# A change to a kernel

A Trainium2 kernel in raw Bass. Each change is traced through the code before it is run; then its result is given, and at the end why.

## The inputs

From the reference program:

~~~python
kernel_name = 'mk_metaformer_d2_conv_nchw512_r4_cc1b7e'
~~~

The reference program's inputs, by name, type and shape:

~~~text
x: float32 [2, 128, 64, 64]
L0_conv_w1: float32 [128, 1, 64, 1]
L0_conv_w2: float32 [128, 1, 1, 64]
L0_conv_g1: float32 [128]
L0_conv_b1: float32 [128]
L0_conv_g2: float32 [128]
L0_conv_b2: float32 [128]
L0_conv_lw1: float32 [256, 128]
L0_conv_lb1: float32 [256]
L0_conv_lw2: float32 [128, 256]
L0_conv_lb2: float32 [128]
L0_ffn_Wr: float32 [8, 128]
L0_ffn_br: float32 [8]
L0_ffn_W1: float32 [8, 128, 512]
L0_ffn_b1: float32 [8, 512]
L0_ffn_W2: float32 [8, 512, 128]
L0_ffn_b2: float32 [8, 128]
L1_conv_w1: float32 [8, 128]
L1_conv_b1: float32 [8]
L1_conv_w2: float32 [128, 8]
L1_conv_b2: float32 [128]
L1_ffn_gate_w: float32 [128, 8]
L1_ffn_gate_b: float32 [8]
L1_ffn_w1: float32 [8, 128, 512]
L1_ffn_b1: float32 [8, 512]
L1_ffn_w2: float32 [8, 512, 128]
L1_ffn_b2: float32 [8, 128]
~~~

## The kernel

This version passes the check below. Parts that the changes do not touch are left out, as marked.

~~~python
from contextlib import ExitStack
import numpy as np
import concourse.bass as bass
from concourse import mybir
ALU = mybir.AluOpType
ACT = mybir.ActivationFunctionType
AX = mybir.AxisListType
F32 = mybir.dt.float32
BF16 = mybir.dt.bfloat16
I32 = mybir.dt.int32
U32 = mybir.dt.uint32
P = 128
IMAGES, SIDE = 2, 64
TOKENS = SIDE * SIDE
BLOCKS = TOKENS // P
GROUP = 4
GROUPS = BLOCKS // GROUP
EXPERTS, CHOICES, HIDDEN = 8, 2, 512
CHUNKS = HIDDEN // P
PAIRS = CHOICES * TOKENS
SLOTS = 256
HALVES = SLOTS // P
FULL = -((EXPERTS * P - PAIRS) // SLOTS)
SPLIT = -((2 * FULL - (PAIRS - EXPERTS) // P - EXPERTS) // HALVES)
TILES = FULL + SPLIT
LOADS = FULL + SPLIT * HALVES
EMPTY = 2 * PAIRS
RING = 4
W_RING = 8
QUARTERS = 4
KERNELS = 7
BANDS = 3
SHARED = SIDE * 3 // 4
UNITS = 4
HALF = BLOCKS // 2
BIAS = 2 * HIDDEN
EXPERT = BIAS + CHUNKS + 1
FIRST = 7 * P + 6
LATER = 3 * EXPERTS + 1
ROWS = 4 * P + 1
W_AHEAD = 6
G_AHEAD = 4
G_FIRST = 2
RUNS = [(0, 1), (2, 3)]
BY_SCALAR = [(3, 7), (1, 4, 7)]
BY_VECTOR = sum(GROUPS - len(groups) for groups in BY_SCALAR)
AFTER_UP, AFTER_DOWN = 0.3, 0.6
def mixing(b, read, state, norm, route, slots, rows, invert):
    u = 2 + b
    steps = [(read, "outputs", b, 0, 1, 2, 3)]
    steps += [(state[q], "mix_state", b, q) for q in range(QUARTERS)]
    steps += [(norm, "mix_norm", b, *range(QUARTERS)), (norm, "mix_score", b), (norm + AFTER_UP, "mix_score_out", b)]
    for half in range(2):
        steps += [(route[half], "route_turn", u, half), (route[half], "route_products", u, half)]
    steps += [(slots, "route_slots", u), (slots, "route_exp", u)]
    steps += [(rows[q], "route_rows", u, q) for q in range(QUARTERS)]
    steps += [(invert[i], "route_invert", u, *divmod(i, 2)) for i in range(2 * CHOICES)]
    return steps + [(rows[-1], "route_store", u)]
WHEN = [
# ... lines 60 to 70 left out
    def __init__(self, sem, eng):
        self.sem, self.eng, self.n = sem, eng, 0
    def step(self, ins=None):
        self.n += 1
        if ins is not None:
            ins.then_inc(self.sem, 1)
    def wait(self, back=0):
        self.eng.wait_ge(self.sem, self.n - back)
class Tile:
    def __init__(self, unit, j):
        self.s = unit * TILES + j
        run = next(r for r in RUNS if unit in r)
        self.first, self.last = run[0] * TILES, (run[-1] + 1) * TILES - 1
    def at(self, d=0):
        return divmod(self.s + d, TILES)
    def has(self, d=0):
        return self.first <= self.s + d <= self.last
    def old(self, d):
        return self.s + d >= 0
    def drains(self):
        return self.last <= self.s <= self.last + 1
    def done(self, d=0, per=1, part=None):
        return (self.s + d) * per + (per if part is None else part)
    def slot(self, n, d=0):
        return (self.s + d) % n
    def landed(self, d=0, each=1):
        return ((self.s + d) // RING + 1) * 16 * each
    def parts(self, d=0):
        return HALVES if self.at(d)[1] >= FULL else 1
    def load(self, h=0, d=0):
        unit, at = self.at(d)
        return unit * LOADS + (at if at < FULL else FULL + HALVES * (at - FULL) + h)
def columns(t, d=0):
    n = t.parts(d)
    return [(h, slice(h * SLOTS // n, (h + 1) * SLOTS // n)) for h in range(n)]
def tile_of_load(n):
    unit, i = divmod(n, LOADS)
    return unit * TILES + (i if i < FULL else FULL + (i - FULL) // HALVES)
def tile_steps(unit, step, between):
    extra = 2 * ends_run(unit)
    def insert(at):
        if round(at, 1) in between:
            between[round(at, 1)]()
    for j in range(TILES + extra):
        insert(j)
        step(Tile(unit, j), lambda part, j=j: insert(j + part))
    if extra:
        insert(TILES + extra)
def begins_run(u):
    return any(u == r[0] for r in RUNS)
def ends_run(u):
    return any(u == r[-1] for r in RUNS)
def plan(u, **work):
    found = {}
    for at, name, *args in WHEN[u]:
        if name in work:
            at = round(at, 1)
            before = found.get(at)
            found[at] = (lambda before=before, f=work[name], args=args: (before and before(), f(*args)))
    return found
def build(nc, x, x_tokens, experts, first, later, rows, out):
    with ExitStack() as ctx:
        def sb(name, shape, dt=F32):
            return ctx.enter_context(nc.sbuf_tensor(name, shape, dt))
        def ps(name, shape, dt=F32):
            return ctx.enter_context(nc.psum_tensor(name, shape, dt))
        def sem(name):
            return ctx.enter_context(nc.semaphore(name))
        xn_rows = [nc.dram_tensor(f"xn_rows{u}", [TOKENS, P], F32).ap() for u in range(UNITS)]
        y_rows = [nc.dram_tensor(f"y_rows{u}", [PAIRS, P], F32).ap() for u in range(UNITS)]
# ... lines 141 to 144 left out
        work_tok = [w[:].rearrange("p (t c) -> p t c", t=BLOCKS) for w in work]
        ident = sb("ident", [P, P])
        ones = sb("ones", [P, P], BF16)
        before = sb("before", [P, P], BF16)
        lane = sb("lane", [P, P, GROUP], BF16)
        block_no = sb("block_no", [P, TILES * HALVES, GROUP], BF16)
        seat_no = sb("seat_no", [P, LOADS])
        unit_step = sb("unit_step", [P, 2 * EXPERTS])
# ... lines 153 to 203 left out
        gamma, beta, lb1 = [shared[:, 7 * P + 2 * i:7 * P + 2 * i + 2] for i in range(3)]
        lines = shared[:, 12 * P:14 * P].rearrange("p (k b s) -> p k b s", k=2, b=IMAGES)
        hot_blocks = sb("hot_blocks", [P, TILES * HALVES * BLOCKS])
        first_stats = hot_blocks[:, 0:12 * BLOCKS].rearrange("p (t s) -> p t s", s=6)
        first_mean, first_var, first_tmp, first_rstd, first_shift = [
            hot_blocks[:, (12 + 2 * i) * BLOCKS:(14 + 2 * i) * BLOCKS] for i in range(5)]
        place_b = sb("place_b", [P, 2, CHOICES, BLOCKS], BF16)
        tile_e = sb("tile_e", [P, 2, LOADS])
        rows_f = sb("rows_f", [P, 2, TILES * HALVES])
        tile_expert = [sb(f"tile_expert{i}", [P, LOADS], I32) for i in range(2)]
        tile_rows = [sb(f"tile_rows{i}", [P, TILES, 2, HALVES], U32) for i in range(2)]
        gap_parts = sb("gap_parts", [P, GROUPS])
        gap = sb("gap", [P, 1])
        mix_h = sb("mix_h", [EXPERTS, 1])
        mix_s = sb("mix_s", [P, 4])
        mix_hot = sb("mix_hot", [P, 3, KERNELS])
        xg = sb("xg", [P, RING, HALVES, P])
        xT = sb("xT", [P, 2, SLOTS])
        expert = sb("expert", [P, W_RING, EXPERT])
        hT = sb("hT", [P, 2, CHUNKS, SLOTS])
        yT = sb("yT", [P, 2, SLOTS])
        yr = sb("yr", [P, RING, HALVES, P])
        by_row = [m.rearrange("p (h w) -> p h w", h=SIDE)
                  for m in (work[2][:], expert[:].rearrange("p w e -> p (w e)")[:, 0:TOKENS])]
        def one_hots(u, k):
            lanes = shared if k == 0 else hT if u == 0 else work[1]
            blocks = hot_blocks if k == 0 else work[2]
            if lanes is hT:
                lanes = hT[:].rearrange("p a c s -> p (a c s)")
            return (lanes[:, 0:P * BLOCKS // 2].bitcast(BF16).rearrange("p (g q t) -> p g q t", g=GROUPS, t=GROUP),
                    blocks[:, 0:TILES * HALVES * BLOCKS].bitcast(BF16)
                    .rearrange("p (g a q t) -> p g a q t", a=2, g=GROUPS, t=GROUP))
        xT_ps = ps("xT_ps", [P, 512])
        h_ps = [ps(f"h_ps{i}", [P, 2, SLOTS]) for i in range(2)]
        yT_ps = ps("yT_ps", [P, 512])
        yr_ps = ps("yr_ps", [P, 4, P])
        turn_ps = ps("turn_ps", [P, 2, 512])
        acc_ps = ps("acc_ps", [P, 512])
        s_par = sem("params_loaded")
        s_first = sem("gate_parameters_loaded")
        s_x = [sem(f"image{b}_loaded") for b in range(IMAGES)]
        s_x_tok = [[sem(f"image{b}_tokens{q}_loaded") for q in range(QUARTERS)] for b in range(IMAGES)]
        s_const = sem("constants_made")
        s_own = sem("vector_steps")
        s_turned = sem("turn_bank_filled")
        s_freed = [sem(f"turn_bank{i}_freed") for i in range(2)]
        s_acc = sem("acc_bank_filled")
        s_acc_free = sem("acc_bank_freed")
        s_ready = sem("vector_result_for_tensor")
        s_ln_act = sem("group_normalised_by_scalar")
        s_ln = sem("normalised_group_for_tensor")
        s_state = sem("state_for_tensor")
        s_exp_in = sem("exp_input_ready")
        s_exp = sem("exp_done")
# ... lines 258 to 265 left out
        s_hot_used = sem("one_hots_used")
        s_gath = [sem(f"gathered{i}") for i in range(RING)]
        s_w = [sem(f"weights_loaded{i}") for i in range(W_RING)]
        s_xt_ps = sem("x_turned")
        s_xt_sb = sem("x_turned_copied")
        s_h_ps = sem("hidden_made")
        s_h_sb = sem("hidden_activated")
        s_y_ps = sem("expert_out_made")
        s_y_sb = sem("expert_out_copied")
        s_yr_ps = sem("out_rows_turned")
        s_yr_sb = sem("out_rows_copied")
        s_scat = [sem(f"scattered{i}") for i in range(RING)]
        s_buf = sem("work_buffers_free")
        s_y_in = [[sem(f"outputs{u}_piece{q}_loaded") for q in range(GROUPS if u == UNITS - 1 else QUARTERS)]
                  for u in range(UNITS)]
        s_shared = sem("last_outputs_times_shares")
        s_done = sem("output_stored")
        PARAMETERS = 2
        IDENT, CONSTS = 2, 18
        BANKS = (1 + 2 * GROUPS + 3) + UNITS * (GROUPS + 2) + IMAGES * (2 * GROUPS + 2)
        def quarter(q):
            return slice(q * BLOCKS // QUARTERS, (q + 1) * BLOCKS // QUARTERS)
        def pieces(u):
            return GROUPS if u == UNITS - 1 else QUARTERS
        def piece(u, q):
            return slice(q * BLOCKS // pieces(u), (q + 1) * BLOCKS // pieces(u))
        def combined(u):
            return BY_VECTOR + 2 * IMAGES * GROUPS + (u - IMAGES) * GROUPS
        def groups_of(*quarters):
            return [g for q in quarters for g in range(q * GROUPS // QUARTERS, (q + 1) * GROUPS // QUARTERS)]
        def banks_read(eng, n):
            for i in range(2):
                eng.wait_ge(s_freed[i], (n + 1 - i) // 2 + 1)
        block = ctx.enter_context(nc.Block())
        @block.sync
        def _(sp):
            loads = [0]
            def load_weights(upto):
                while loads[0] < upto:
# ... lines 305 to 307 left out
                    if i == 0:
                        sp.wait_ge(s_experts, unit + 1)
                    if n >= W_RING:
                        sp.wait_ge(s_y_sb, tile_of_load(n - W_RING) + 1)
                    e = sp.value_load(tile_expert[b][0:1, bass.ds(i, 1)], min_val=0, max_val=EXPERTS - 1)
                    w = n % W_RING
                    sp.dma_start(expert[:, w, :], experts[layer, bass.ds(e, 1)].rearrange("a p n -> (a p) n")) \
                        .then_inc(s_w[w], 16)
                    loads[0] += 1
            def store_normalised(u):
                for q in range(QUARTERS):
                    sp.wait_ge(s_xn, u * QUARTERS + q + 1)
                    sp.dma_start(xn_rows[u].rearrange("(p t) c -> p t c", t=BLOCKS)[:, quarter(q), :],
                                 work_tok[0][:, quarter(q), :]).then_inc(s_xn_st[u], 16)
            def load_outputs(u, *quarters):
                if quarters[0] == 0:
                    last = Tile(u, TILES - 1)
                    for d in range(RING):
                        sp.wait_ge(s_scat[last.slot(RING, -d)], last.landed(-d, HALVES))
                    sp.wait_ge(s_buf, u + 1)
                for q in quarters:
                    for k in range(CHOICES):
                        sp.dma_start(work_tok[1 + k][:, piece(u, q), :],
                                     y_rows[u].rearrange("(k p t) c -> k p t c", k=CHOICES, t=BLOCKS)[k][:, piece(u, q), :]) \
                            .then_inc(s_y_in[u][q], 16)
            def store_image(b):
                u = UNITS - IMAGES + b
                for q in range(pieces(u)):
                    sp.wait_ge(s_ln, combined(u) + (q + 1) * GROUPS // pieces(u))
                    sp.dma_start(out[b][:, piece(u, q), :], tok[b][:, piece(u, q), :]).then_inc(s_done, 16)
            def weights(u):
                end = LOADS * (next(r[-1] for r in RUNS if u in r) + 1)
                def step(t, mid):
                    if t.has():
                        load_weights(min(end, t.load(t.parts() - 1) + 1 + W_AHEAD))
                tile_steps(u, step, plan(u, route_store=store_normalised, outputs=load_outputs, last_store=store_image))
            sp.dma_start(par[:], later).then_inc(s_par, 16)
            sp.dma_start(par_e[:], rows).then_inc(s_par, 16)
            for b in range(IMAGES):
                for q in range(QUARTERS):
                    sp.dma_start(tok[b][:, quarter(q), :], x_tokens[b][:, quarter(q), :]).then_inc(s_x_tok[b][q], 16)
            sp.dma_start(shared[:, 0:FIRST], first).then_inc(s_first, 16)
            for b in range(IMAGES):
                sp.dma_start(state[b][:], x[b].rearrange("c h w -> c (h w)")).then_inc(s_x[b], 16)
# ... lines 352 to 356 left out
        def _(pool):
            big = dict(allow_small_or_imprecise_dtypes=True)
            pool.memset(ident[:], 0.0).then_inc(s_const, 1)
            pool.wait_ge(s_const, 1)
            pool.affine_select(out=ident[:], in_=ident[:], compare_op=ALU.not_equal, fill=1.0, base=0,
                               pattern=[[-1, P]], channel_multiplier=1).then_inc(s_const, 1)
            pool.memset(ones[:], 1.0).then_inc(s_const, 1)
# ... lines 364 to 373 left out
            pool.iota(lane[:], [[1, P], [0, GROUP]], base=0, channel_multiplier=0, **big).then_inc(s_const, 1)
            pool.iota(block_no[:], [[1, TILES * HALVES], [0, GROUP]], base=0, channel_multiplier=0, **big).then_inc(s_const, 1)
            pool.iota(seat_no[:, 0:FULL], [[HALVES, FULL]], base=0, channel_multiplier=0, **big).then_inc(s_const, 1)
            pool.iota(seat_no[:, FULL:LOADS], [[1, LOADS - FULL]], base=HALVES * FULL, channel_multiplier=0, **big) \
                .then_inc(s_const, 1)
            pool.memset(unit_step[:], 1.0).then_inc(s_const, 1)
# ... lines 380 to 383 left out
            def gather(t, d):
                s = t.slot(RING, d)
                unit, at = t.at(d)
                if t.old(d - RING):
                    pool.wait_ge(s_xt_ps, t.done(d - RING))
                for h in range(HALVES):
                    pool.indirect_dma_start(xg[:, s, h, :], None, xn_rows[unit],
                                            bass.IndirectOffsetOnAxis(ap=tile_rows[unit % 2][:, at, 0, h:h + 1], axis=0)) \
                        .then_inc(s_gath[s], 16)
            def scatter(t, d):
                s = t.slot(RING, d)
                unit, at = t.at(d)
                pool.wait_ge(s_yr_sb, t.done(d))
                for h in range(HALVES):
                    pool.indirect_dma_start(y_rows[unit],
                                            bass.IndirectOffsetOnAxis(ap=tile_rows[unit % 2][:, at, 1, h:h + 1], axis=0),
                                            yr[:, s, h, :], None, bounds_check=PAIRS - 1, oob_is_err=False) \
                        .then_inc(s_scat[s], 16)
            def begin(u, ahead):
                pool.wait_ge(s_rows, u + 1)
                pool.wait_ge(s_xn_st[u], 16 * QUARTERS)
                for d in ahead:
                    gather(Tile(u, 0), d)
            for u in range(UNITS):
# ... lines 408 to 412 left out
                def step(t, mid):
                    if t.has(G_AHEAD):
                        if t.at(G_AHEAD) == (u + 1, 0):
                            pool.wait_ge(s_rows, u + 2)
                            pool.wait_ge(s_xn_st[u + 1], 16 * QUARTERS)
                        gather(t, G_AHEAD)
                    if t.s == t.last + 1 and u + 1 < UNITS:
                        begin(u + 1, range(G_FIRST))
                    if t.has(-2):
                        scatter(t, -2)
                tile_steps(u, step, plan(u))
        @block.scalar
        def _(act):
            turned = Count(s_turned, act)
            def next_bank():
                s = turned.n % 2
                turned.step()
                turned.wait()
                return s, turn_ps[:, s, :]
            def to_tokens(b, *parts):
                for g in [g for part in parts for g in range(part * GROUPS // 2, (part + 1) * GROUPS // 2)]:
                    s, bank = next_bank()
                    act.activation(tok[b][:, g * GROUP:(g + 1) * GROUP, :], bank.rearrange("p (t c) -> p t c", t=GROUP),
                                   ACT.Copy).then_inc(s_freed[s], 1)
            def copy_group(dst, g, sums=None):
                s, bank = next_bank()
                more = {} if sums is None else dict(accum_out=sums[:, g:g + 1])
                act.activation(dst[:, g * 512:(g + 1) * 512], bank, ACT.Copy, **more).then_inc(s_freed[s], 1)
            def to_channels(dst, *parts, sums=None):
                for g in groups_of(*parts):
                    copy_group(dst, g, sums)
            def copy_x(t, d):
                act.wait_ge(s_xt_ps, t.done(d))
                if t.old(d - 2):
                    act.wait_ge(s_h_ps, t.done(d - 2, 2))
                act.activation(xT[:, t.slot(2, d), :], xT_ps[:, 0:SLOTS], ACT.Copy).then_inc(s_xt_sb, 1)
            def activate(t):
                s = t.slot(2)
                unit, at = t.at()
                if t.old(-2):
                    act.wait_ge(s_y_ps, t.done(-2))
                func = ACT.Gelu if unit // IMAGES else ACT.Gelu_apprx_tanh
                for c in range(CHUNKS):
                    if c % 2 == 0:
                        act.wait_ge(s_h_ps, t.done(0, 2, c // 2 + 1))
                    for h, cols in columns(t):
                        ins = act.activation(hT[:, s, c, cols], h_ps[c // 2][:, c % 2, cols], func,
                                             bias=expert[:, t.load(h) % W_RING, BIAS + c:BIAS + c + 1])
                    if c % 2:
                        ins.then_inc(s_h_sb, 1)
            def copy_y(t, d):
                s = t.slot(2, d)
                act.wait_ge(s_y_ps, t.done(d))
                if t.old(d - 2):
                    act.wait_ge(s_yr_ps, t.done(d - 2))
                for h, cols in columns(t, d):
                    ins = act.activation(yT[:, s, cols], yT_ps[:, cols], ACT.Identity,
                                         bias=expert[:, t.load(h, d) % W_RING, EXPERT - 1:EXPERT])
                ins.then_inc(s_y_sb, 1)
            def copy_rows(t, d):
                s = t.slot(RING, d)
                if t.old(d - RING):
                    act.wait_ge(s_scat[s], t.landed(d - RING, HALVES))
                act.wait_ge(s_yr_ps, t.done(d))
                act.activation(yr[:, s, :, :], yr_ps[:, 0:HALVES, :], ACT.Copy).then_inc(s_yr_sb, 1)
            def route_exp(u):
                act.wait_ge(s_exp_in, 2 + u)
                act.activation(prob[:], za[:], ACT.Exp).then_inc(s_exp, 1)
                turned.n += 2
            def route_turn(u, *parts):
                to_tokens(u % IMAGES, *parts)
            def route_rows(u, *parts):
                if parts[0] == 0:
                    if u:
                        act.wait_ge(s_xn_st[u - 1], 16 * QUARTERS)
                    act.wait_ge(s_stats, u + 2)
                for part in parts:
                    for t in range(BLOCKS)[quarter(part)]:
                        ins = act.activation(work_tok[0][:, t, :], tok[u % IMAGES][:, t, :], ACT.Identity,
                                             bias=shift[:, t:t + 1], scale=rstd[:, t:t + 1])
                    ins.then_inc(s_xn, 1)
            def mix_state(b, *parts):
                to_channels(state[b], *parts)
            def mix_norm(b, *parts):
                to_channels(work[1], *parts, sums=gap_parts)
            def mix_score(b):
                turned.n += 2
            def last_products():
                u = UNITS - 1
                for q in range(pieces(u)):
                    act.wait_ge(s_y_in[u][q], 16 * CHOICES)
                    for t in range(BLOCKS)[piece(u, q)]:
                        ins = act.activation(work_tok[CHOICES][:, t, :], work_tok[CHOICES][:, t, :], ACT.Copy,
                                             scale=share[u % IMAGES][:, CHOICES - 1, t:t + 1])
                    ins.then_inc(s_shared, 1)
            def tiles(u):
                if begins_run(u):
                    copy_x(Tile(u, 0), 0)
                def step(t, mid):
                    if t.has(1):
                        copy_x(t, 1)
                    if t.has(0):
                        activate(t)
                    mid(AFTER_UP)
                    if t.has(-1):
                        copy_y(t, -1)
                    mid(AFTER_DOWN)
                    if t.has(-2) and t.s <= t.last:
                        copy_rows(t, -2)
                    if t.drains():
                        copy_rows(t, -1)
                tile_steps(u, step, plan(u, route_turn=route_turn, route_exp=route_exp, mix_state=mix_state, mix_norm=mix_norm,
                                              route_rows=route_rows, mix_score=mix_score))
            turned.n += 1
            act.wait_ge(s_stats, 1)
            for b in range(IMAGES):
                for g in BY_SCALAR[b]:
                    for t in range(g * GROUP, (g + 1) * GROUP):
                        i = b * BLOCKS + t
                        ins = act.activation(tok[b][:, t, :], tok[b][:, t, :], ACT.Identity,
                                             bias=first_shift[:, i:i + 1], scale=first_rstd[:, i:i + 1])
                    ins.then_inc(s_ln_act, 1)
                for g in range(GROUPS):
                    copy_group(work[b], g)
            turned.n += 2
            act.wait_ge(s_exp_in, 1)
            act.activation(soft[:, 0, :], turn_ps[0:IMAGES, (turned.n - 1) % 2, 0:P], ACT.Exp, bias=soft_s[:, 1:2],
                           accum_out=soft_s[:, 2:3]).then_inc(s_exp, 1)
            turned.n += 1
# ... lines 542 to 549 left out
        def _(pe):
            used = [0]
            def use():
                n = used[0]
                used[0] += 1
                pe.wait_ge(s_freed[n % 2], n // 2 + 1)
                return turn_ps[:, n % 2, :]
            def turn_blocks(source, group, to_tokens=True):
                bank = use()
                for k in range(GROUP):
                    t = group * GROUP + k
                    mm = pe.transpose(bank[:, k * P:(k + 1) * P], source(t), ident[:])
                mm.then_inc(s_turned, 1)
            def channel(b):
                return lambda t: state[b][:, t * P:(t + 1) * P]
            def route_turn(u, *parts):
                for part in parts:
                    pe.wait_ge(s_state, 2 * u + 1 + part)
                    for g in range(part * GROUPS // 2, (part + 1) * GROUPS // 2):
                        turn_blocks(channel(u % IMAGES), g)
            def route_products(u, *parts):
                layer, b = divmod(u, IMAGES)
                if parts[0] == 0:
                    pe.wait_ge(s_acc_free, 2 * u + 1)
                for t in [t for part in parts for t in range(part * BLOCKS // 2, (part + 1) * BLOCKS // 2)]:
                    mm = pe.matmul(acc_ps[:, t * EXPERTS:(t + 1) * EXPERTS], channel(b)(t), routerT[:, layer, :],
                                   start=True, stop=True)
                if parts[-1] == 1:
                    mm.then_inc(s_acc, 1)
            def route_slots(u):
                wait_ready()
                for lhs in (before, ones):
                    bank = use()
                    pe.matmul(bank[:, 0:EXPERTS * BLOCKS], lhs[:], chosen_any[:].rearrange("p e t -> p (e t)"),
                              start=True, stop=True).then_inc(s_turned, 1)
            def route_invert(u, k, half):
                pe.wait_ge(s_acc_free, 2 * u + 2)
                n = TILES * HALVES
                pe.wait_ge(s_hot, (u * CHOICES + k) * 2 + half + 1)
                hot_lane, hot_block = one_hots(u, k)
                for t in range(half * HALF, (half + 1) * HALF):
                    mm = pe.matmul(acc_ps[:, 0:2 * n], hot_lane[:, t // GROUP, :, t % GROUP],
                                   hot_block[:, t // GROUP, :, :, t % GROUP]
                                   .rearrange("p a q -> p (a q)"), start=(k == 0 and t == 0),
                                   stop=(k == CHOICES - 1 and t == BLOCKS - 1))
                mm.then_inc(s_hot_used, 1)
            ready = [0]
            def wait_ready():
                ready[0] += 1
                pe.wait_ge(s_ready, ready[0])
            def turn_x(t, d):
                pe.wait_ge(s_gath[t.slot(RING, d)], t.landed(d, HALVES))
                if t.old(d - 1):
                    pe.wait_ge(s_xt_sb, t.done(d - 1))
                for h in range(HALVES):
                    mm = pe.transpose(xT_ps[:, h * P:(h + 1) * P], xg[:, t.slot(RING, d), h, :], ident[:])
                mm.then_inc(s_xt_ps, 1)
            def up(t):
                pe.wait_ge(s_xt_sb, t.done())
                for h in range(t.parts()):
                    pe.wait_ge(s_w[t.load(h) % W_RING], (t.load(h) // W_RING + 1) * 16)
                for c in range(CHUNKS):
                    if c % 2 == 0 and t.old(-1):
                        pe.wait_ge(s_h_sb, t.done(-1, 2, c // 2 + 1))
                    for h, cols in columns(t):
                        mm = pe.matmul(h_ps[c // 2][:, c % 2, cols], expert[:, t.load(h) % W_RING, c * P:(c + 1) * P],
                                       xT[:, t.slot(2), cols], start=True, stop=True)
                    if c % 2:
                        mm.then_inc(s_h_ps, 1)
            def down(t, d):
                s = t.slot(2, d)
                if t.old(d - 1):
                    pe.wait_ge(s_y_sb, t.done(d - 1))
                for h, cols in columns(t, d):
                    for c in range(CHUNKS):
                        if c % 2 == 0 and h == 0:
                            pe.wait_ge(s_h_sb, t.done(d, 2, c // 2 + 1))
                        mm = pe.matmul(yT_ps[:, cols], expert[:, t.load(h, d) % W_RING, HIDDEN + c * P:HIDDEN + (c + 1) * P],
                                       hT[:, s, c, cols], start=(c == 0), stop=(c == CHUNKS - 1))
                mm.then_inc(s_y_ps, 1)
            def turn_y(t, d):
                s = t.slot(2, d)
                pe.wait_ge(s_y_sb, t.done(d))
                if t.old(d - 1):
                    pe.wait_ge(s_yr_sb, t.done(d - 1))
                for h in range(HALVES):
                    mm = pe.transpose(yr_ps[:, h, :], yT[:, s, h * P:(h + 1) * P], ident[:])
                mm.then_inc(s_yr_ps, 1)
            def mix_state(b, *parts):
                turn_back(lambda t: tok[b][:, t, :], groups_of(*parts))
            def mix_norm(b, *parts):
                turn_back(lambda t: work_tok[0][:, t, :], groups_of(*parts))
            def mix_score(b):
                wait_ready()
                bank = use()
                pe.matmul(bank[0:EXPERTS, 0:1], mix_w1T, gap[:], start=True, stop=True).then_inc(s_turned, 1)
            def mix_score_out(b):
                wait_ready()
                bank = use()
                pe.matmul(bank[:, 0:1], mix_w2T, mix_h[:], start=True, stop=True).then_inc(s_turned, 1)
            def tiles(u):
                if begins_run(u):
                    turn_x(Tile(u, 0), 0)
                def step(t, mid):
                    if t.has(1):
                        turn_x(t, 1)
                    if t.has(0):
                        up(t)
                    mid(AFTER_UP)
                    if t.has(-1):
                        down(t, -1)
                    mid(AFTER_DOWN)
                    if t.has(-2) and t.s <= t.last:
                        turn_y(t, -2)
                    if t.drains():
                        turn_y(t, -1)
                tile_steps(u, step, plan(u, route_turn=route_turn, route_products=route_products,
                                             route_slots=route_slots,
                                             route_invert=route_invert, mix_state=mix_state, mix_norm=mix_norm, mix_score=mix_score,
                                             mix_score_out=mix_score_out))
            ln = [0]
            def turn_back(source, groups=range(GROUPS)):
                for g in groups:
                    ln[0] += 1
                    pe.wait_ge(s_ln, ln[0])
                    turn_blocks(source, g)
# ... lines 676 to 678 left out
            for layer in range(2):
                mm = pe.transpose(bank[:, layer * EXPERTS:(layer + 1) * EXPERTS], router[:, layer, :],
                                  ident[0:EXPERTS, 0:EXPERTS])
            mm.then_inc(s_turned, 1)
            by_scalar = [0]
            def turn_first(b):
                for g in range(GROUPS):
                    if g in BY_SCALAR[b]:
                        by_scalar[0] += 1
                        pe.wait_ge(s_ln_act, by_scalar[0])
                    else:
                        ln[0] += 1
                        pe.wait_ge(s_ln, ln[0])
                    turn_blocks(lambda t: tok[b][:, t, :], g)
            turn_first(0)
            turn_first(1)
            chunk = TOKENS // GROUPS
            def add_slabs(bank, slab):
                for g in range(GROUPS):
                    mm = pe.matmul(bank, ident[:], slab(g), start=(g == 0), stop=(g == GROUPS - 1))
                mm.then_inc(s_sum, 1)
            pe.wait_ge(s_mul, 1)
            add_slabs(h_ps[0][:].rearrange("p a s -> p (a s)"), lambda g: tok_flat[0][:, g * chunk:(g + 1) * chunk])
            pe.wait_ge(s_mul, 2)
            add_slabs(yT_ps[:].rearrange("p (h w) -> p h w", h=SIDE),
                      lambda g: by_row[0][:, :, g * SIDE // GROUPS:(g + 1) * SIDE // GROUPS])
            pe.wait_ge(s_mul, 3)
            add_slabs(h_ps[1][:].rearrange("p a s -> p (a s)"), lambda g: tok_flat[1][:, g * chunk:(g + 1) * chunk])
            pe.wait_ge(s_const, CONSTS)
            pe.wait_ge(s_first, 16)
            wait_ready()
            bank = use()
            for j in range(2):
                for k in range(IMAGES):
                    mm = pe.matmul(bank[:, j * IMAGES:(j + 1) * IMAGES], lw1[:, k, j * P:(j + 1) * P], dots_in[:, k, :],
                                   start=(k == 0), stop=(k == IMAGES - 1))
            mm.then_inc(s_turned, 1)
            wait_ready()
            bank = use()
            pe.matmul(bank[0:IMAGES, 0:P], unit_step[0:1, 0:IMAGES], gate_b2, start=True, stop=False)
            for j in range(2):
                mm = pe.matmul(bank[0:IMAGES, 0:P], hid[:, j, :], lw2T[:, j, :], start=False, stop=(j == 1))
            mm.then_inc(s_turned, 1)
            wait_ready()
            bank = use()
            pe.transpose(bank[:, 0:IMAGES], soft[:, 1, :], ident[0:IMAGES, 0:IMAGES]).then_inc(s_turned, 1)
            route_turn(0, 0, 1)
            route_products(0, 0, 1)
# ... lines 727 to 733 left out
        def _(dve):
# ... lines 735 to 737 left out
            def op(ins):
                own.step(ins)
                own.wait()
            def read():
                bank = turned.n % 2
                turned.step()
                turned.wait()
                return turn_ps[:, bank, :]
            def rsqrt(v, y, tmp):
                op(dve.tensor_scalar(tmp.bitcast(I32), v.bitcast(I32), 1, None, ALU.logical_shift_right))
                op(dve.tensor_scalar(y.bitcast(I32), tmp.bitcast(I32), -1.0, float(0x5F3759DF), ALU.mult, ALU.add))
                for _ in range(3):
                    op(dve.tensor_tensor(tmp, y, y, ALU.mult))
                    op(dve.scalar_tensor_tensor(tmp, tmp, -0.5, v, ALU.mult, ALU.mult))
                    op(dve.scalar_tensor_tensor(y, tmp, 1.5, y, ALU.add, ALU.mult))
            def moments(st, n, m, v, tmp, eps):
                op(dve.tensor_tensor(tmp, st[:, :, 1], st[:, :, 4], ALU.subtract))
                op(dve.tensor_tensor(m, st[:, :, 1], st[:, :, 4], ALU.add))
                op(dve.tensor_scalar(m, m, 0.5, None, ALU.mult))
                op(dve.scalar_tensor_tensor(tmp, tmp, 0.25, tmp, ALU.mult, ALU.mult))
                op(dve.tensor_tensor(v, st[:, :, 2], st[:, :, 5], ALU.add))
                op(dve.scalar_tensor_tensor(v, v, 1.0 / (2 * n), tmp, ALU.mult, ALU.add))
                op(dve.tensor_scalar(v, v, eps, None, ALU.add))
            def token_stats(eps, to=rstd):
                moments(stats[:], P // 2, mean[:], var[:], tmp_s[:], eps)
                rsqrt(var[:], to[:], tmp_s[:])
            def set_shift(to=shift, scale=rstd):
                op(dve.scalar_tensor_tensor(to[:], mean[:], -1.0, scale[:], ALU.mult, ALU.mult))
                dve.sem_inc(s_stats, 1)
            def to_tokens(b):
                for g in range(GROUPS):
                    s = turned.n % 2
                    turned.step()
                    dve.wait_ge(s_freed[s], (turned.n - 1) // 2 + 2)
                    for t in range(g * GROUP, (g + 1) * GROUP):
                        ins = dve.bn_stats(stats[:, t, :], tok[b][:, t, :])
                op(ins)
            def to_channels(groups=GROUPS):
                turned.n += groups
                banks_read(dve, turned.n)
            def normalise(src, dst):
                for g in range(GROUPS):
                    for t in range(g * GROUP, (g + 1) * GROUP):
                        ins = dve.tensor_scalar(dst[:, t, :], src[:, t, :], mean[:, t:t + 1], rstd[:, t:t + 1],
                                                ALU.subtract, ALU.mult)
                    groups.step(ins)
            def bc(ap, shape):
                return ap.to_broadcast(shape)
# ... lines 786 to 788 left out
            def parameters():
                dve.wait_ge(s_par, 16 * PARAMETERS)
                op(dve.tensor_reduce(router_sum[:], router, AX.X, ALU.add))
                op(dve.tensor_scalar(router_sum[:], router_sum[:], -1.0 / P, None, ALU.mult))
                dve.tensor_scalar(router[:, 0, :], router[:, 0, :], router_sum[:, 0:1], None, ALU.add)
                dve.tensor_scalar(router[:, 1, :], router[:, 1, :], router_sum[:, 1:2], None, ALU.add).then_inc(s_ready, 1)
                bank = read()
                dve.tensor_copy(routerT[:].rearrange("p l e -> p (l e)"), bank[:, 0:2 * EXPERTS]).then_inc(s_freed[(turned.n - 1) % 2], 1)
# ... lines 797 to 807 left out
            for b in range(IMAGES):
                for g in range(GROUPS):
                    if g in BY_SCALAR[b]:
                        continue
                    for t in range(g * GROUP, (g + 1) * GROUP):
                        i = b * BLOCKS + t
                        ins = dve.tensor_scalar(tok[b][:, t, :], tok[b][:, t, :], first_mean[:, i:i + 1],
                                                first_rstd[:, i:i + 1], ALU.subtract, ALU.mult)
                    groups.step(ins)
            dve.wait_ge(s_first, 16)
            for b in range(IMAGES):
                turned.n += GROUPS
                banks_read(dve, turned.n)
                img, by_h = (m.rearrange("p (h w) -> p h w", h=SIDE) for m in (work[b][:], tok_flat[b]))
                dve.tensor_tensor(by_h, img, bc(conv_w[:, 0, :].unsqueeze(2), [P, SIDE, SIDE]), ALU.mult).then_inc(s_mul, 1)
                ins = dve.tensor_tensor(by_row[b], img, bc(conv_w[:, 1, :].unsqueeze(1), [P, SIDE, SIDE]), ALU.mult)
                if b == 0:
                    ins.then_inc(s_mul, 1)
                else:
                    op(ins)
            op(dve.tensor_reduce(lines[:, 1, 1, :], by_row[1], AX.X, ALU.add))
            summed = ((lines[:, 0, 0, :], h_ps[0][:].rearrange("p a (h w) -> p w (a h)", w=SIDE)),
                      (lines[:, 1, 0, :], yT_ps[:].rearrange("p (h w) -> p h w", h=SIDE)),
                      (lines[:, 0, 1, :], h_ps[1][:].rearrange("p a (h w) -> p w (a h)", w=SIDE)))
            for n, (line, slab) in enumerate(summed):
                dve.wait_ge(s_sum, n + 1)
                op(dve.tensor_reduce(line, slab, AX.X, ALU.add))
            for k in range(2):
                op(dve.bn_stats(stats[:, k, :], lines[:, k, :, :].rearrange("p b s -> p (b s)")))
            moments(stats[:, 0:2, :], SIDE, mean[:, 0:2], var[:, 0:2], tmp_s[:, 0:2], 1e-5)
            rsqrt(var[:, 0:2], rstd[:, 0:2], tmp_s[:, 0:2])
            op(dve.tensor_tensor(line_mul[:], gamma, rstd[:, 0:2], ALU.mult))
            op(dve.tensor_tensor(line_add[:], mean[:, 0:2], line_mul[:], ALU.mult))
            op(dve.tensor_tensor(line_add[:], beta, line_add[:], ALU.subtract))
            for k in range(2):
                line = lines[:, k, :, :].rearrange("p b s -> p (b s)")
                op(dve.tensor_scalar(line, line, line_mul[:, k:k + 1], line_add[:, k:k + 1], ALU.mult, ALU.add))
                op(dve.tensor_scalar(line, line, 0.0, None, ALU.max))
            op(dve.tensor_tensor(lines[:, 0, :, :], lines[:, 0, :, :], lines[:, 1, :, :], ALU.mult))
            op(dve.tensor_reduce(dots[:], lines[:, 0, :, :], AX.X, ALU.add))
            dve.wait_ge(s_const, CONSTS)
            by_half = [P, IMAGES, IMAGES]
# ... lines 850 to 867 left out
            def halves():
                for q in range(2):
                    yield slice(q * TOKENS // 2, (q + 1) * TOKENS // 2)
            def add_gated(b):
                dve.wait_ge(s_x[b], 16)
                for half in halves():
                    dve.scalar_tensor_tensor(state[b][:, half], work[b][:, half], gate[:, b:b + 1],
                                             state[b][:, half], ALU.mult, ALU.add).then_inc(s_state, 1)
            def one_hot(k):
                op(dve.tensor_reduce(top[:, 1, :], zb[:], AX.X, ALU.max))
                op(dve.tensor_tensor(chosen[:, k, :, :].rearrange("p e t -> p t e"), zb[:],
                                     bc(top[:, 1, :].unsqueeze(2), [P, BLOCKS, EXPERTS]), ALU.is_equal))
            def route(u):
# ... lines 881 to 898 left out
                one_hot(0)
                first = chosen[:, 0, :, :].rearrange("p e t -> p t e")
                op(dve.scalar_tensor_tensor(z[:], first, -3.0e38, z[:], ALU.mult, ALU.add))
                op(dve.tensor_reduce(top[:, 1, :], z[:], AX.X, ALU.max))
                op(dve.tensor_tensor(zb[:], z[:], bc(top[:, 1, :].unsqueeze(2), full), ALU.is_ge))
# ... lines 904 to 916 left out
                op(dve.tensor_scalar(n_tiles_i[:], counts, float(P - 1), None, ALU.add))
                op(dve.tensor_scalar(n_tiles_i[:], n_tiles_i[:], SLOTS.bit_length() - 1, None, ALU.logical_shift_right))
                op(dve.tensor_scalar(whole, n_tiles_i[:], float(HALVES), None, ALU.mult))
                op(dve.tensor_scalar(seat_thr[:, 0, :], whole, float(P), None, ALU.mult))
                op(dve.tensor_tensor(single, seat_thr[:, 0, :], counts, ALU.is_lt))
# ... lines 922 to 935 left out
                def tile_experts():
                    shape = [P, LOADS, 2 * EXPERTS]
                    first = TILES * HALVES * BLOCKS
                    tile_cmp = work[2][:, first:first + LOADS * 2 * EXPERTS].rearrange("p (j e) -> p j e", j=LOADS)
                    op(dve.tensor_tensor(tile_cmp, bc(seats[:, 1, :].unsqueeze(1), shape),
                                         bc(seat_no[:].unsqueeze(2), shape), ALU.is_le))
                    op(dve.tensor_reduce(tile_e[:, 0, :], tile_cmp, AX.X, ALU.add))
                    op(dve.tensor_scalar(tile_e[:, 1, :], tile_e[:, 0, :], float(EXPERTS), -float(EXPERTS), ALU.is_ge, ALU.mult))
                    op(dve.tensor_tensor(tile_e[:, 0, :], tile_e[:, 0, :], tile_e[:, 1, :], ALU.add))
                    op(dve.tensor_scalar(tile_e[:, 0, :], tile_e[:, 0, :], float(EXPERTS - 1), None, ALU.min))
                    op(dve.tensor_copy(tile_expert[hot][:], tile_e[:, 0, :]))
                    dve.sem_inc(s_experts, 1)
# ... lines 948 to 954 left out
                op(dve.tensor_copy(place_b[:], place_i[:, 1:3, :, :]))
                n = TILES * HALVES
                for k in range(CHOICES):
                    hot_lane, hot_block = one_hots(u, k)
                    for half in range(2):
                        gs = slice(half * GROUPS // 2, (half + 1) * GROUPS // 2)
                        def by_group(row):
                            return row.rearrange("p (g t) -> p g t", t=GROUP)[:, gs, :].unsqueeze(2)
                        lanes, blocks = [P, GROUPS // 2, P, GROUP], [P, GROUPS // 2, n, GROUP]
                        dve.tensor_tensor(hot_lane[:, gs, :, :], bc(lane[:].unsqueeze(1), lanes),
                                          bc(by_group(place_b[:, 0, k, :]), lanes), ALU.is_equal)
# ... lines 966 to 1037 left out
                def bands(low, high, n=BANDS):
                    edges = [low + i * (high - low) // n for i in range(n + 1)]
                    return [slice(a, b) for a, b in zip(edges, edges[1:])]
                def grow_across(low=0, high=SIDE, n=BANDS):
                    for r in bands(low, high, n):
                        dve.tensor_tensor(across[:, r, 1:last], pool_in[:, r, 0:edge], pool_in[:, r, 2:SIDE], ALU.max)
                    op(dve.tensor_copy(across[:, low:high, 0:SIDE:last], pool_in[:, low:high, 1:last:edge - 1]))
                def grow_down(low=0, high=SIDE, n=BANDS):
                    for r in bands(max(low, 1), min(high, last), n):
                        ins = dve.tensor_tensor(pool_in[:, r, :], across[:, r.start - 1:r.stop - 1, :],
                                                across[:, r.start + 1:r.stop + 1, :], ALU.max)
                    rows = slice(0 if low == 0 else last, SIDE if high == SIDE else 1, last)
                    inner = slice(1 if low == 0 else edge, last if high == SIDE else 2, edge - 1)
                    op(dve.tensor_copy(pool_in[:, rows, :], across[:, inner, :]))
                def with_centre(to):
                    for r in bands(0, SIDE):
                        ins = dve.tensor_tensor(to[:, r, :], across[:, r, :], pool_in[:, r, :], ALU.max)
                    op(ins)
                def add_weighted(k, low=0, high=SIDE, n=BANDS):
                    for r in bands(low, high, n):
                        part = slice(r.start * SIDE, r.stop * SIDE)
                        ins = dve.scalar_tensor_tensor(state[b][:, part], work[1][:, part], mix_hot[:, 0, k:k + 1],
                                                       state[b][:, part], ALU.mult, ALU.add)
                    return ins
# ... lines 1062 to 1105 left out
LAYERS = [("L0_ffn_W1", "L0_ffn_b1", "L0_ffn_W2", "L0_ffn_b2"), ("L1_ffn_w1", "L1_ffn_b1", "L1_ffn_w2", "L1_ffn_b2")]
def laid_out(inputs):
# ... lines 1108 to 1116 left out
    first = np.concatenate([np.concatenate([lw1, lw1]).reshape(P, 4 * P), lw2T, a["L0_conv_w1"].reshape(P, SIDE),
                            a["L0_conv_w2"].reshape(P, SIDE), a["L0_conv_g1"][:, None], a["L0_conv_g2"][:, None],
                            a["L0_conv_b1"][:, None], a["L0_conv_b2"][:, None], a["L0_conv_lb1"].reshape(2, P).T], axis=1)
    later = np.concatenate([np.tile(a["L0_ffn_br"][None], (P, 1)), np.tile(a["L1_ffn_gate_b"][None], (P, 1)),
                            a["L1_conv_w1"].T, a["L1_conv_b2"][:, None]], axis=1)
    rows = np.concatenate([a["L0_ffn_Wr"], a["L1_ffn_gate_w"].T, a["L1_conv_w2"].T, a["L1_conv_b1"][:, None],
                           np.tile(a["L0_conv_lb2"][None], (EXPERTS, 1))], axis=1)
    x_tokens = a["x"].reshape(IMAGES, P, BLOCKS, P).transpose(0, 3, 2, 1)
    return dict(x=a["x"], x_tokens=x_tokens, experts=experts, first=first, later=later, rows=rows)
def kernel(**inputs):
# ... lines 1127 to 1130 left out
    for name, a in laid_out(inputs).items():
        a = np.ascontiguousarray(a)
        arrays[f"in_{name}"] = a
        args[name] = nc.dram_tensor(f"in_{name}", a.shape, mybir.dt.from_np(a.dtype), kind="ExternalInput").ap()
    out = nc.dram_tensor("out_0", (IMAGES, P, BLOCKS, P), F32, kind="ExternalOutput").ap()
# ... lines 1136 to 1140 left out
~~~

## The check

Each version is built for the chip and then run in the instruction-level simulator with its race detector on. The run must end, and the outputs must be finite and agree with the reference within bounds. A version can fail by a data race, a semaphore race, a deadlock, NaN or inf, wrong values, a read of memory that it has not written, or a refusal by the build. The simulator fills memory that was never written with NaN and refuses most reads of bytes that still belong to an earlier tile.

## Change 1, to the kernel above

~~~diff
--- before.py
+++ after.py
@@ -233,10 +233,11 @@
             return (lanes[:, 0:P * BLOCKS // 2].bitcast(BF16).rearrange("p (g q t) -> p g q t", g=GROUPS, t=GROUP),
                     blocks[:, 0:TILES * HALVES * BLOCKS].bitcast(BF16)
                     .rearrange("p (g a q t) -> p g a q t", a=2, g=GROUPS, t=GROUP))
-        xT_ps = ps("xT_ps", [P, 512])
+        turned_ps = ps("turned_ps", [P, 2, SLOTS])
+        xT_ps = turned_ps[:, 0, :]
+        yr_ps = turned_ps[:, 1, :].rearrange("p (h c) -> p h c", h=HALVES)
         h_ps = [ps(f"h_ps{i}", [P, 2, SLOTS]) for i in range(2)]
-        yT_ps = ps("yT_ps", [P, 512])
-        yr_ps = ps("yr_ps", [P, 4, P])
+        yT_ps = [ps(f"yT_ps{i}", [P, 512]) for i in range(2)]
         turn_ps = ps("turn_ps", [P, 2, 512])
         acc_ps = ps("acc_ps", [P, 512])
         s_par = sem("params_loaded")
@@ -466,7 +467,7 @@
                 if t.old(d - 2):
                     act.wait_ge(s_yr_ps, t.done(d - 2))
                 for h, cols in columns(t, d):
-                    ins = act.activation(yT[:, s, cols], yT_ps[:, cols], ACT.Identity,
+                    ins = act.activation(yT[:, s, cols], yT_ps[s][:, cols], ACT.Identity,
                                          bias=expert[:, t.load(h, d) % W_RING, EXPERT - 1:EXPERT])
                 ins.then_inc(s_y_sb, 1)
             def copy_rows(t, d):
@@ -509,10 +510,10 @@
                 if begins_run(u):
                     copy_x(Tile(u, 0), 0)
                 def step(t, mid):
+                    if t.has(0):
+                        activate(t)
                     if t.has(1):
                         copy_x(t, 1)
-                    if t.has(0):
-                        activate(t)
                     mid(AFTER_UP)
                     if t.has(-1):
                         copy_y(t, -1)
@@ -601,6 +602,9 @@
                 pe.wait_ge(s_gath[t.slot(RING, d)], t.landed(d, HALVES))
                 if t.old(d - 1):
                     pe.wait_ge(s_xt_sb, t.done(d - 1))
+                rows = -1 if t.s + d == t.first else d - 4
+                if t.old(rows):
+                    pe.wait_ge(s_yr_sb, t.done(rows))
                 for h in range(HALVES):
                     mm = pe.transpose(xT_ps[:, h * P:(h + 1) * P], xg[:, t.slot(RING, d), h, :], ident[:])
                 mm.then_inc(s_xt_ps, 1)
@@ -618,13 +622,13 @@
                         mm.then_inc(s_h_ps, 1)
             def down(t, d):
                 s = t.slot(2, d)
-                if t.old(d - 1):
-                    pe.wait_ge(s_y_sb, t.done(d - 1))
+                if t.old(d - 2):
+                    pe.wait_ge(s_y_sb, t.done(d - 2))
                 for h, cols in columns(t, d):
                     for c in range(CHUNKS):
                         if c % 2 == 0 and h == 0:
                             pe.wait_ge(s_h_sb, t.done(d, 2, c // 2 + 1))
-                        mm = pe.matmul(yT_ps[:, cols], expert[:, t.load(h, d) % W_RING, HIDDEN + c * P:HIDDEN + (c + 1) * P],
+                        mm = pe.matmul(yT_ps[s][:, cols], expert[:, t.load(h, d) % W_RING, HIDDEN + c * P:HIDDEN + (c + 1) * P],
                                        hT[:, s, c, cols], start=(c == 0), stop=(c == CHUNKS - 1))
                 mm.then_inc(s_y_ps, 1)
             def turn_y(t, d):
@@ -632,6 +636,7 @@
                 pe.wait_ge(s_y_sb, t.done(d))
                 if t.old(d - 1):
                     pe.wait_ge(s_yr_sb, t.done(d - 1))
+                pe.wait_ge(s_xt_sb, min(t.s + 1, t.last) + 1)
                 for h in range(HALVES):
                     mm = pe.transpose(yr_ps[:, h, :], yT[:, s, h * P:(h + 1) * P], ident[:])
                 mm.then_inc(s_yr_ps, 1)
@@ -651,10 +656,10 @@
                 if begins_run(u):
                     turn_x(Tile(u, 0), 0)
                 def step(t, mid):
+                    if t.has(0):
+                        up(t)
                     if t.has(1):
                         turn_x(t, 1)
-                    if t.has(0):
-                        up(t)
                     mid(AFTER_UP)
                     if t.has(-1):
                         down(t, -1)
@@ -700,7 +705,7 @@
             pe.wait_ge(s_mul, 1)
             add_slabs(h_ps[0][:].rearrange("p a s -> p (a s)"), lambda g: tok_flat[0][:, g * chunk:(g + 1) * chunk])
             pe.wait_ge(s_mul, 2)
-            add_slabs(yT_ps[:].rearrange("p (h w) -> p h w", h=SIDE),
+            add_slabs(yT_ps[0][:].rearrange("p (h w) -> p h w", h=SIDE),
                       lambda g: by_row[0][:, :, g * SIDE // GROUPS:(g + 1) * SIDE // GROUPS])
             pe.wait_ge(s_mul, 3)
             add_slabs(h_ps[1][:].rearrange("p a s -> p (a s)"), lambda g: tok_flat[1][:, g * chunk:(g + 1) * chunk])
@@ -827,7 +832,7 @@
                     op(ins)
             op(dve.tensor_reduce(lines[:, 1, 1, :], by_row[1], AX.X, ALU.add))
             summed = ((lines[:, 0, 0, :], h_ps[0][:].rearrange("p a (h w) -> p w (a h)", w=SIDE)),
-                      (lines[:, 1, 0, :], yT_ps[:].rearrange("p (h w) -> p h w", h=SIDE)),
+                      (lines[:, 1, 0, :], yT_ps[0][:].rearrange("p (h w) -> p h w", h=SIDE)),
                       (lines[:, 0, 1, :], h_ps[1][:].rearrange("p a (h w) -> p w (a h)", w=SIDE)))
             for n, (line, slab) in enumerate(summed):
                 dve.wait_ge(s_sum, n + 1)
~~~

### Trace

1. The hunks in order.
   - Allocation: `turned_ps [P, 2, SLOTS]` replaces `xT_ps` and `yr_ps`, which become views of its two halves. `yT_ps` becomes two banks.
   - `copy_y` reads `yT_ps[s]`.
   - ACT `step`: `activate` now precedes `copy_x`.
   - `turn_x`: extra wait on `s_yr_sb`.
   - `down`: waits `s_y_sb` for d-2 instead of d-1 and writes `yT_ps[s]`.
   - `turn_y`: extra wait on `s_xt_sb`.
   - PE `step`: `up` now precedes `turn_x`.
   - `add_slabs` and `summed` use `yT_ps[0]`.

2. Space and shapes. With HALVES = 2 and SLOTS = 256, `turned_ps` is 2 x 256 x 4 = 2048 B, one bank. Banks before: xT 1, h 2, yT 1, yr 1, turn 2, acc 1 = 8. After: turned 1, h 2, yT 2, turn 2, acc 1 = 8, which is exactly the PSUM of a partition. `xT_ps[:, 0:SLOTS]` covers 256 columns of half 0. `yr_ps[:, 0:HALVES, :]` is [P, 2, 128], matching `yr[:, s, :, :]`. Indexing a view again is what `bank[:, k * P:(k + 1) * P]` already does on `turn_ps[:, s, :]`. All PSUM outputs are fp32 and each TensorE write stays in one bank.

3. Numbers for the loops. FULL = 28, SPLIT = -((56 - 63 - 8) // 2) = 8, TILES = 36, LOADS = 44. The runs cover tiles 0..71 and 72..143. The last unit of a run has two extra steps.

4. Can a PE write to `turned_ps` meet an ACT read of the other half? The Trainium skill's PSUM page says that two engines in one bank and quadrant collide even on disjoint columns, so every pair needs an order. There are two such pairs beyond the old ones: `turn_x` against `copy_rows`, and `turn_y` against `copy_x`.

5. `turn_x` against `copy_rows`. In step s, `turn_x(t, 1)` writes tile s+1, with `rows = d - 4` = -3, so it waits `s_yr_sb` >= s-2, meaning rows of tile s-3 are copied. The latest earlier `turn_y` on PE is in step s-1, for tile s-3.
   - s = 0, 1, 2: `t.old(-3)` is false, and no `turn_y` has been issued before step 2's own, which follows its `turn_x`.
   - s = 3: waits for 1; `turn_y` of tile 0 was in step 2, and `copy_rows` of tile 0 makes 1.
   - s = 40: waits for 38, that is tiles 0..37; step 39 turned tile 37.
   - s = 70: writes tile 71, waits for 68; step 69 turned tile 67.
   
   The wait reaches the latest outstanding reader on every trip.

6. Does the start of the second run escape, since the drain turns extra tiles? Step 71 turns y tiles 69 and 70, step 72 (last+1) turns 71. `turn_x(Tile(2, 0), 0)` has t.s + d = 72 = `t.first`, so rows = -1 and the wait is `s_yr_sb` >= 72, all tiles 0..71. Step 72 of the new run then transposes tile 73 with rows = -3 (>= 70), already covered, and no new `turn_y` is issued until step 74. Before that `turn_y`, in step 74, `turn_x` of tile 75 waits >= 72. The special case covers the drain.

7. `turn_y` against `copy_x`. In step s the latest `turn_x` is tile s+1, and the wait is `min(t.s + 1, t.last) + 1` = s+2 on `s_xt_sb`.
   - s = 2: waits 4, the copies of tiles 0..3; tile 3 is the one just turned.
   - s = 40: waits 42, tiles 0..41.
   - s = 71 and 72: waits 72, tiles 0..71, the last of the run.
   
   ACT's next `copy_x` needs a later `turn_x`, and that one waits as in step 5, so a read cannot start beside this `turn_y`. Two turns in step 71 (69, then 70) are separated by `s_yr_sb` done(d - 1): tile 70 waits 70, tiles 0..69 copied.

8. Do the cleared written-bits of a shared bank matter? Each transpose stands alone, and a flag clears bits while data stays, so the other half's values survive. Moreover each half is read before the other half is next written. `yT_ps` groups run to completion in one `cols` range before the second range starts, and only `down` writes a given bank there during the tiles.

9. The weaker `down` wait. Tile s-1 writes bank (s-1) % 2, last used by tile s-3, and `t.old(d - 2)` waits `s_y_sb` >= s-2, the copy of tile s-3. At s = 1 (tile 0) and s = 2 (tile 1) there is nothing older; at s = 3 (tile 2) it waits 1; at s = 72 (tile 71) it waits 70. `copy_y` indexes `yT_ps[s]` with the same `t.slot(2, d)`. A concurrent `copy_y` of tile s-2 is in the other bank. Anything else that relied on the old wait? `hT` reuse is guarded by `s_y_ps` in `activate`, `yT` reuse by `s_yr_ps`, and weight slots by `s_y_sb` in the printed part of `load_weights`. None needs the dropped wait.

10. Can the new orders and waits deadlock? In step s, PE issues up(s), turn_x(s+1), down(s-1), turn_y(s-2); ACT issues activate(s), copy_x(s+1), copy_y(s-1), copy_rows(s-2).
    - up(s) needs copy_x(s), from ACT step s-1, or from the copy before the run at its first tile; it needs the `s_h_sb` of activate(s-1).
    - activate(s) needs up(s) and down(s-2), earlier on PE.
    - turn_x(s+1) needs copy_x(s) and copy_rows(s-3), both from ACT step s-1 or before.
    - copy_x(s+1) needs turn_x(s+1) and up(s-1).
    - down(s-1) needs activate(s-1); copy_y(s-1) needs down(s-1) and turn_y(s-3).
    - turn_y(s-2) needs copy_x(s+1), already ahead of copy_y on ACT, and copy_y(s-2).
    
    Every edge goes to an earlier item, so no cycle appears.

11. Pool and SP side of that question. copy_rows(s-3) needs the scatter of tile s-7, which Pool issues in step s-5 after gathering s-1; turn_x(s+1) needs the gather of s+1, later on Pool in any case. At a unit change gathers wait on `s_rows`; PE and ACT already had turn_x(s+1) and copy_x(s+1) ahead of the same `mid` insertions, and moving `up` and `activate` earlier removes their dependence on that gather. The seam adds no edge there.

12. `xT` after the swap: copy_x(s+1) writes slot (s+1) % 2, last read by up(s-1), and waits `s_h_ps` >= 2s, which is both increments of tiles 0..s-1. up(s) reads the other slot. Disjoint and ordered.

13. Start-up use of `yT_ps[0]`. `add_slabs` writes it and `summed` reads it under `s_sum`; both hunks name bank 0. Tile 0's `down` writes bank 0 only after gathers that require `s_rows`, which follows routing of gated `state` made after these sums on DVE, each closed by `own.wait()`. The hidden lines of route, combine and mix cannot be checked for other uses of the renamed banks.

14. Weighing. The riskiest access is the first `turn_x` of the second run, in a bank that `copy_rows` of tile 71 may still read; `rows = -1 if t.s + d == t.first else d - 4` with its `s_yr_sb` wait closes it. No printed line leaves an unordered pair, cycle or illegal operand, so a clean run is forecast.

Verdict before the run: it passes the check (chance of passing: 90 in 100).

### Result

The version passed the check. It also gave the right result on a Trainium2 chip.

## Why change 1 passed

A near version failed with a data race:

~~~text
PsumBankConflict: PSUM bank conflict (core 0): PE WRITE(xT_ps) and the earlier Activation READ(xT_ps) both use PSUM bank 0, partitions 0-31, and nothing orders them: the earlier instruction is Activation instruction #79 and engine PE is only synchronized with Activation instructions through #78.
Prior Instruction I-5147 : ACT Activation wait:S[x_turned]>=1 out=[dt.float32@xT_set:[[512, 128], [1, 256]]] in=[dt.float32@xT_ps_set:[[512, 128], [1, 256]], 0, 1, 0] func=ActivationFunctionType.Copy  update:S[x_turned_copied]++1
[cut]
~~~

From that version to this one (the hunks that bear on the fault; 7 others are left out):

~~~diff
--- before.py
+++ after.py
@@ -234,8 +234,9 @@
                     blocks[:, 0:TILES * HALVES * BLOCKS].bitcast(BF16)
                     .rearrange("p (g a q t) -> p g a q t", a=2, g=GROUPS, t=GROUP))
-        xT_ps = ps("xT_ps", [P, 2, SLOTS])
+        turned_ps = ps("turned_ps", [P, 2, SLOTS])
+        xT_ps = turned_ps[:, 0, :]
+        yr_ps = turned_ps[:, 1, :].rearrange("p (h c) -> p h c", h=HALVES)
         h_ps = [ps(f"h_ps{i}", [P, 2, SLOTS]) for i in range(2)]
-        yT_ps = ps("yT_ps", [P, 2, SLOTS])
-        yr_ps = ps("yr_ps", [P, 2, HALVES, P])
+        yT_ps = [ps(f"yT_ps{i}", [P, 512]) for i in range(2)]
         turn_ps = ps("turn_ps", [P, 2, 512])
         acc_ps = ps("acc_ps", [P, 512])
@@ -446,5 +447,5 @@
                 if t.old(d - 2):
                     act.wait_ge(s_h_ps, t.done(d - 2, 2))
-                act.activation(xT[:, t.slot(2, d), :], xT_ps[:, t.slot(2, d), :], ACT.Copy).then_inc(s_xt_sb, 1)
+                act.activation(xT[:, t.slot(2, d), :], xT_ps[:, 0:SLOTS], ACT.Copy).then_inc(s_xt_sb, 1)
             def activate(t):
                 s = t.slot(2)
@@ -600,8 +601,11 @@
             def turn_x(t, d):
                 pe.wait_ge(s_gath[t.slot(RING, d)], t.landed(d, HALVES))
-                if t.old(d - 2):
-                    pe.wait_ge(s_xt_sb, t.done(d - 2))
+                if t.old(d - 1):
+                    pe.wait_ge(s_xt_sb, t.done(d - 1))
+                rows = -1 if t.s + d == t.first else d - 4
+                if t.old(rows):
+                    pe.wait_ge(s_yr_sb, t.done(rows))
                 for h in range(HALVES):
-                    mm = pe.transpose(xT_ps[:, t.slot(2, d), h * P:(h + 1) * P], xg[:, t.slot(RING, d), h, :], ident[:])
+                    mm = pe.transpose(xT_ps[:, h * P:(h + 1) * P], xg[:, t.slot(RING, d), h, :], ident[:])
                 mm.then_inc(s_xt_ps, 1)
             def up(t):
@@ -631,8 +635,9 @@
                 s = t.slot(2, d)
                 pe.wait_ge(s_y_sb, t.done(d))
-                if t.old(d - 2):
-                    pe.wait_ge(s_yr_sb, t.done(d - 2))
+                if t.old(d - 1):
+                    pe.wait_ge(s_yr_sb, t.done(d - 1))
+                pe.wait_ge(s_xt_sb, min(t.s + 1, t.last) + 1)
                 for h in range(HALVES):
-                    mm = pe.transpose(yr_ps[:, s, h, :], yT[:, s, h * P:(h + 1) * P], ident[:])
+                    mm = pe.transpose(yr_ps[:, h, :], yT[:, s, h * P:(h + 1) * P], ident[:])
                 mm.then_inc(s_yr_ps, 1)
             def mix_state(b, *parts):
~~~

The change puts `xT_ps` and `yr_ps` in one bank, and the Trainium skill's PSUM page forbids two engines in one bank and quadrant at once, even on disjoint columns. So every PE turn must wait for ACT's last read of either half.

The easiest break is `turn_x` against `copy_rows`. `rows = -1 if t.s + d == t.first else d - 4` with `pe.wait_ge(s_yr_sb, t.done(rows))` demands s-2 in step s, covering tile s-3, the latest turned. At tile 72 it demands 72, covering the drain. In the other direction `pe.wait_ge(s_xt_sb, min(t.s + 1, t.last) + 1)` makes `turn_y` wait for the copy just requested. `t.old(d - 1)` covers each half against itself.

The near version shows what such waits prevent. Its `xT_ps` held two slots in one bank, and `turn_x` waited only for d - 2. For tile 1 (t.s = 0, d = 1) `t.old(-1)` is false, so nothing waited for ACT's copy of tile 0. The message names that read, I-5147, `wait:S[x_turned]>=1`; the PE write is likely tile 1's transpose. Here `t.old(0)` holds and PE waits for `s_xt_sb` 1. The parent kernel had the same d - 1 wait. The near version on a chip: not run.

The trace in hindsight. Steps 5 to 7 decided it: recounted, the waits are s-2 in step s (38 at s = 40, 68 at s = 70), 72 at the second run's start, and 4, 42, 72 and 72 for `turn_y` at s = 2, 40, 71 and 72. The near version's own pair, `turn_x` against `copy_x` in one bank, was left among "the old ones" in step 4 and its d - 1 wait was not counted; that wait holds. Steps 11 and 13 lean partly on left-out lines (`s_rows`, route, combine, mix), and the pass settles in the simulator that these hide no conflict or deadlock. The chip run gave the right result too.

To carry over. When PSUM buffers are merged into one bank or given two slots in one bank, check each TensorE write against the last ScalarE read of every part of that bank, including the first trips, the drain and the next run's start; different columns do not separate them.
